# A change to a kernel

A Trainium2 kernel in Tile for eight cores. Each change is traced through the code before it is run; then its result is given, and at the end why.

## The inputs

From the reference program:

~~~python
kernel_name = 'mk_decoder_postln_d1_seqx_r4_303fdc'
~~~

The reference program's inputs, by name, type and shape, before any split over the cores:

~~~text
x: bfloat16 [32, 256, 256]
ctx_1024: bfloat16 [32, 256, 256]
L0_attn_Wq: bfloat16 [256, 256]
L0_attn_Wf: bfloat16 [256, 256]
L0_attn_Wi: bfloat16 [256, 256]
L0_attn_g_weight: bfloat16 [256]
L0_attn_Wo: bfloat16 [256, 256]
L0_xattn_w_kv: bfloat16 [256, 2048]
L0_xattn_w_q: bfloat16 [256, 1024]
L0_xattn_w_out1: bfloat16 [1024, 256]
L0_xattn_w_out2: bfloat16 [256, 256]
L0_xattn_gamma: bfloat16 [256]
L0_ffn_gate_w: bfloat16 [256, 8]
L0_ffn_gate_b: bfloat16 [8]
L0_ffn_w1: bfloat16 [8, 256, 512]
L0_ffn_b1: bfloat16 [8, 512]
L0_ffn_w2: bfloat16 [8, 512, 256]
L0_ffn_b2: bfloat16 [8, 256]
~~~

## The kernel

This version passes the check below.

~~~python
import contextlib
import numpy as np
from concourse import mybir
BF = mybir.dt.bfloat16
F32 = mybir.dt.float32
U16 = mybir.dt.uint16
I32 = mybir.dt.int32
A = mybir.ActivationFunctionType
OP = mybir.AluOpType
X = mybir.AxisListType.X
C_Q = 0.5 * 32 ** -0.5
LN_EPS = 1e-5
def input_shard_spec():
    s = (("core_a", "core_b", "hbm"), None, None)
    return {"x": s, "ctx_1024": s}
def level_masks():
    s = np.arange(32)[:, None]
    t = np.arange(32)[None, :]
    def lev(h):
        return (s // (2 * h) == t // (2 * h)) & ((s // h) % 2 == 0) & ((t // h) % 2 == 1)
    ms = [lev(1), lev(2), lev(4), lev(8) | lev(16)]
    return np.tile(np.stack(ms, axis=1).astype(np.uint16), (4, 1, 1))
def kernel(tc, ins, outs):
    nc = tc.nc
    V, S, G, T = nc.vector, nc.scalar, nc.gpsimd, nc.tensor
    out = outs[0]
    with contextlib.ExitStack() as es:
        cst = es.enter_context(tc.sbuf_pool(name="cst", bufs=1))
        wk = es.enter_context(tc.sbuf_pool(name="wk", bufs=2))
        sm = es.enter_context(tc.sbuf_pool(name="sm", bufs=4))
        ps = es.enter_context(tc.psum_pool(name="ps", bufs=1))
        body = es.enter_context(contextlib.ExitStack())
        body.enter_context(tc.block(schedule_with_timeline_sim=True))
        glst = contextlib.ExitStack()
        gl = glst.enter_context(tc.sbuf_pool(name="gl", bufs=1))
        NB = {"g": 4, "s": 2, "o": 2}
        def bank(tag, shape, dt=F32):
            return ps.tile(shape, dt, name="p" + tag, tag="p" + tag, bufs=NB[tag])
        def merge(*streams):
            live = [[t, i, t, n, g] for i, (t, n, g) in enumerate(streams)]
            while live:
                u = min(live, key=lambda u: (u[0], u[1]))
                try:
                    u[0] = u[2] + u[3] * next(u[4])
                except StopIteration:
                    live.remove(u)
        xt = cst.tile([128, 8, 256], BF, name="xt", tag="xt")
        ctx = cst.tile([128, 2050], BF, name="ctx")
        ct = ctx[:, 0:2048].rearrange("p (t d) -> p t d", d=256)
        wq1 = cst.tile([128, 2, 256], BF, name="wq1")
        wf1 = cst.tile([128, 2, 256], BF, name="wf1")
        wi1 = cst.tile([128, 2, 256], BF, name="wi1")
        wo1 = cst.tile([128, 2, 256], BF, name="wo1")
        wkv = gl.tile([128, 2, 2048], BF, name="wkv")
        wq2 = cst.tile([128, 2, 1024], BF, name="wq2")
        wu1 = cst.tile([128, 8, 256], BF, name="wu1")
        wu2 = cst.tile([128, 2, 256], BF, name="wu2")
        gw = cst.tile([128, 2], BF, name="gw")
        gam = cst.tile([128, 256], BF, name="gam")
        gtw = cst.tile([128, 2, 8], BF, name="gtw")
        gtb = cst.tile([128, 8], BF, name="gtb")
        b1r = cst.tile([32, 128], BF, name="b1r")
        b2r = cst.tile([8, 256], BF, name="b2r")
        mask = cst.tile([128, 4, 32], U16, name="mask")
        w1 = cst.tile([128, 8, 2, 512], BF, name="w1")
        w2 = cst.tile([128, 8, 4, 256], BF, name="w2")
        mt = nc.inline_tensor(level_masks().reshape(128, 128), name="lmask")
        def wload(eng, t, n):
            eng.dma_start(out=t[:], in_=ins[n].rearrange("(k p) n -> p k n", p=128))
        xs = ins["x"].rearrange("b (i p) d -> p (b i) d", p=128)
        cs = ins["ctx_1024"].rearrange("b (i p) d -> p (b i) d", p=128)
        nc.sync.dma_start(out=xt[:, 0:2], in_=xs[:, 0:2])
        wload(nc.scalar, wf1, "L0_attn_Wf")
        wload(nc.scalar, wq1, "L0_attn_Wq")
        wload(nc.sync, wi1, "L0_attn_Wi")
        nc.sync.dma_start(out=mask[:].rearrange("p a b -> p (a b)"), in_=mt[:])
        nc.sync.dma_start(out=xt[:, 2:4], in_=xs[:, 2:4])
        nc.sync.dma_start(out=ct[:, 0:4], in_=cs[:, 0:4])
        wload(nc.sync, wkv, "L0_xattn_w_kv")
        nc.sync.dma_start(out=xt[:, 4:8], in_=xs[:, 4:8])
        nc.sync.dma_start(out=ct[:, 4:8], in_=cs[:, 4:8])
        wload(nc.sync, wo1, "L0_attn_Wo")
        nc.sync.dma_start(out=gw[:], in_=ins["L0_attn_g_weight"].rearrange("(k p) -> p k", p=128))
        wload(nc.sync, wq2, "L0_xattn_w_q")
        wload(nc.sync, wu1, "L0_xattn_w_out1")
        wload(nc.sync, wu2, "L0_xattn_w_out2")
        nc.sync.dma_start(out=gam[:], in_=ins["L0_xattn_gamma"][:].partition_broadcast(128))
        wload(nc.sync, gtw, "L0_ffn_gate_w")
        nc.sync.dma_start(out=gtb[:], in_=ins["L0_ffn_gate_b"][:].partition_broadcast(128))
        nc.sync.dma_start(out=b1r[:], in_=ins["L0_ffn_b1"].rearrange("e (m p) -> (e m) p", p=128))
        nc.sync.dma_start(out=b2r[:], in_=ins["L0_ffn_b2"][:, :])
        for e in range(8):
            nc.sync.dma_start(out=w1[:, e], in_=ins["L0_ffn_w1"][e].rearrange("(k p) n -> p k n", p=128))
            nc.sync.dma_start(out=w2[:, e], in_=ins["L0_ffn_w2"][e].rearrange("(k p) n -> p k n", p=128))
        ident = cst.tile([128, 128], BF, name="ident")
        G.memset(ident[:], 0.0)
        G.affine_select(out=ident[:], in_=ident[:], compare_op=OP.not_equal, fill=1.0, base=0, pattern=[[-1, 128]], channel_multiplier=1)
        ones = cst.tile([128, 1], BF, name="ones")
        G.memset(ones[:], 1.0)
        hsel = cst.tile([128, 4], BF, name="hsel")
        i32 = cst.tile([128, 32], BF, name="i32")
        G.memset(i32[:], 0.0)
        G.memset(hsel[:], 0.0)
        for c in range(4):
            r = slice(c * 32, c * 32 + 32)
            G.memset(hsel[r, c:c + 1], 1.0)
            G.affine_select(out=i32[r], in_=i32[r], compare_op=OP.not_equal, fill=1.0, base=0, pattern=[[-1, 32]], channel_multiplier=1)
        mhalf = cst.tile([128, 8], F32, name="mhalf")
        G.memset(mhalf[:], -0.5)
        tie = cst.tile([128, 8], F32, name="tie")
        for e in range(8):
            G.memset(tie[:, e:e + 1], -e * 2.0 ** -22)
        V2 = [cst.tile([128, 4, 16, 65], BF, name=f"V2{g}") for g in range(2)]
        for g in range(2):
            G.memset(V2[g][:, :, :, 64:65], 1.0)
        kT = [cst.tile([128, 8, 512], BF, name=f"kT{g}") for g in range(2)]
        ATf = [gl.tile([128, 4, 4, 128], BF, name=f"ATf{i}") for i in range(2)]
        gwf = cst.tile([128, 2], F32, name="gwf")
        wo1g = cst.tile([128, 2, 256], BF, name="wo1g")
        b1c = cst.tile([128, 32], F32, name="b1c")
        def late_consts():
            V.tensor_copy(gwf[:], gw[:])
            for k in range(2):
                V.tensor_scalar(wo1g[:, k], wo1[:, k], gwf[:, k:k + 1], None, OP.mult)
            pb = bank("o", [128, 32], BF)
            T.transpose(pb[:], b1r[:], ident[0:32, 0:32])
            V.tensor_copy(b1c[:], pb[:])
        def rstd_of(dst, src, n):
            G.tensor_tensor(dst, src, mhalf[:, 0:n], OP.pow)
        def after(inst, anchor):
            if anchor is not None:
                dep = mybir.DependencyInfo(mybir.DependencyClass.NoSync, mybir.DependencyReason.DATA)
                tc.add_manual_dep(inst.ins, anchor.ins.name, dep, reason="queue order")
        def transposed(tag, src, dst, tt0, ntt, anchor=None):
            pt = bank(tag, [128, 2, ntt * 128], BF)
            for cb in range(2):
                for i in range(ntt):
                    after(T.transpose(pt[:, cb, i * 128:(i + 1) * 128], src[:, tt0 + i, cb * 128:(cb + 1) * 128], ident[:]), anchor)
            V.tensor_copy(dst, pt[:])
        rcp = cst.tile([128, 4, 4, 2, 4], F32, name="rcp")
        x1 = cst.tile([128, 8, 256], BF, name="x1")
        x2 = xt
        mine = ctx
        def layernorm_to(dst, y, tag, n=2):
            mv = sm.tile([128, n, 2], F32, name="mv", tag="mv" + tag)
            for i in range(n):
                st = sm.tile([128, 6], F32, name="st", tag="st" + tag)
                V.bn_stats(st[:], y(i))
                V.bn_aggr(mv[:, i], st[:])
            ve = sm.tile([128, n], F32, name="ve", tag="ve" + tag)
            V.tensor_scalar(ve[:], mv[:, :, 1], LN_EPS, None, OP.add)
            rs = sm.tile([128, n], F32, name="rs", tag="rs" + tag)
            rstd_of(rs[:], ve[:], n)
            for i in range(n):
                V.tensor_scalar(dst(i), y(i), mv[:, i, 0:1], rs[:, i:i + 1], OP.subtract, OP.mult)
        G.memset(mine[:, 2048:2050], 1.0)
        def kv_proj(g):
            cT = gl.tile([128, 2, 512], BF, name="cT")
            transposed("o", ct, cT[:], g * 4, 4)
            for hp in range(8):
                p = bank("s", [128, 512])
                for k in range(2):
                    T.matmul(p[:], wkv[:, k, hp * 128:(hp + 1) * 128], cT[:, k], start=k == 0, stop=k == 1)
                S.copy(kT[g][:, hp], p[:])
                yield (hp + 1) / 16
            for tt in range(4):
                for n in range(2):
                    p = bank("s", [128, 8, 64])
                    for k in range(2):
                        T.matmul(p[:].rearrange("p a b -> p (a b)"), cT[:, k, tt * 128:(tt + 1) * 128],
                                 wkv[:, k, 1024 + n * 512:1024 + (n + 1) * 512], start=k == 0, stop=k == 1)
                    S.copy(V2[g][:, tt, n * 8:(n + 1) * 8, 0:64], p[:])
                    yield (9 + tt * 2 + n) / 16
        def gla(g):
            N = 22
            xT = wk.tile([128, 2, 256], BF, name="xT", tag="xT", bufs=4)
            transposed("o", xt, xT[:], g * 2, 2)
            Q = gl.tile([128, 512], BF, name="Q", tag="Q", bufs=6)
            K = gl.tile([128, 512], BF, name="K", tag="K", bufs=6)
            a = gl.tile([128, 512], F32, name="a", tag="a", bufs=2)
            v = gl.tile([128, 2, 256], BF, name="v", tag="v", bufs=3)
            def project(w):
                p = bank("g", [128, 512])
                for hf in range(2):
                    for k in range(2):
                        T.matmul(p[:, hf * 256:hf * 256 + 256], w[:, k, hf * 128:(hf + 1) * 128], xT[:, k], start=k == 0, stop=k == 1)
                return p
            p = project(wf1)
            th = gl.tile([128, 512], F32, name="th", tag="th", bufs=3)
            S.activation(th[:], p[:], A.Tanh, scale=0.5)
            G.tensor_scalar(a[:], th[:], 0.5, 0.5, OP.mult, OP.add)
            V.tensor_scalar(K[:], th[:], -0.5, 0.5, OP.mult, OP.add)
            yield 1 / N
            p = project(wq1)
            tq = gl.tile([128, 512], F32, name="tq", tag="th", bufs=3)
            S.activation(tq[:], p[:], A.Tanh, scale=0.5)
            V.scalar_tensor_tensor(Q[:], tq[:], 1.0, p[:], OP.add, OP.mult)
            yield 2 / N
            p = bank("o", [128, 2, 256])
            for tt in range(2):
                for k in range(2):
                    T.matmul(p[:, tt], xT[:, k, tt * 128:(tt + 1) * 128], wi1[:, k], start=k == 0, stop=k == 1)
            S.copy(v[:], p[:])
            yield 3 / N
            AT32 = gl.tile([128, 4, 4, 32], BF, name="AT32", tag="AT32", bufs=3)
            af = ATf[g % 2]
            if g < 2:
                G.memset(af[:], 0.0)
            def pairs(p, hd, h):
                r = slice(hd * 32, hd * 32 + 32)
                for j in range(4):
                    for c in range(4):
                        t0 = j * 128 + c * 32
                        m, ta = (16, 16) if h == 16 else (32, 0)
                        T.matmul(p[c * 32:c * 32 + m, j, ta:32], K[r, t0:t0 + m], Q[r, t0 + ta:t0 + 32],
                                 start=True, stop=True, tile_position=(hd * 32, c * 32))
            def put(p, hd, li):
                V.copy_predicated(AT32[:, hd], mask[:, li].unsqueeze(1).to_broadcast([128, 4, 32]), p[:])
            def update(h, Q, K, Ah):
                n = 512 // (2 * h)
                Qn = gl.tile([128, 512], BF, name="Q", tag="Q", bufs=6)
                Kn = gl.tile([128, 512], BF, name="K", tag="K", bufs=6)
                q0, q1, k0, k1 = [u[:].rearrange("p (n two h) -> p n two h", two=2, h=h) for u in (Q, Qn, K, Kn)]
                Av = Ah.rearrange("p (n two) -> p n two", two=2)
                V.tensor_tensor(q1[:, :, 1], q0[:, :, 1], Av[:, :, 0].unsqueeze(2).to_broadcast([128, n, h]), OP.mult)
                G.tensor_tensor(k1[:, :, 0], k0[:, :, 0], Av[:, :, 1].unsqueeze(2).to_broadcast([128, n, h]), OP.mult)
                V.tensor_copy(q1[:, :, 0], q0[:, :, 0])
                S.copy(k1[:, :, 1], k0[:, :, 1])
                if h == 64:
                    return Qn, Kn, None
                A2 = gl.tile([128, n], F32, name="A2", tag=f"A{h}", bufs=2)
                G.tensor_tensor(A2[:], Av[:, :, 0], Av[:, :, 1], OP.mult)
                return Qn, Kn, A2[:]
            Qa = gl.tile([128, 512], BF, name="Q", tag="Q", bufs=6)
            W = [gl.tile([128, 512], BF, name="W", tag="W", bufs=3) for _ in range(2)]
            V.tensor_tensor(Qa[:], Q[:], a[:], OP.mult)
            V.tensor_tensor(W[0][:], Q[:], K[:], OP.mult)
            V.tensor_tensor(W[1][:, 0:511], K[:, 0:511], Qa[:, 1:512], OP.mult)
            G.memset(W[1][:, 511:512], 0.0)
            Q = Qa
            yield 4 / N
            pd = bank("g", [128, 2, 4, 4])
            for w in range(2):
                for j in range(4):
                    T.matmul(pd[:, w, :, j], W[w][:, j * 128:j * 128 + 128], hsel[:], start=True, stop=True)
            D0 = gl.tile([128, 16], BF, name="D0", tag="D0", bufs=2)
            S.copy(D0[:], pd[:, 0].rearrange("p a b -> p (a b)"))
            at32 = AT32[:].rearrange("p a b t -> p (a b) t")
            G.tensor_tensor(at32, i32[:].unsqueeze(1).to_broadcast([128, 16, 32]), D0[:].unsqueeze(2).to_broadcast([128, 16, 32]), OP.mult)
            V.copy_predicated(at32, mask[:, 0].unsqueeze(1).to_broadcast([128, 16, 32]),
                              pd[:, 1].rearrange("p a b -> p (a b)").unsqueeze(2).to_broadcast([128, 16, 32]))
            Q, K, Ah = update(1, Q, K, a[:])
            yield 5 / N
            for hd in range(4):
                p = bank("g", [128, 4, 32])
                pairs(p, hd, 2)
                put(p, hd, 1)
            Q, K, Ah = update(2, Q, K, Ah)
            yield 7 / N
            for hd in range(4):
                p = bank("g", [128, 4, 32])
                pairs(p, hd, 4)
                put(p, hd, 2)
            Q, K, Ah = update(4, Q, K, Ah)
            yield 9 / N
            pg = [bank("g", [128, 4, 32]) for _ in range(4)]
            for hd in range(4):
                pairs(pg[hd], hd, 8)
            Q, K, Ah = update(8, Q, K, Ah)
            for hd in range(4):
                pairs(pg[hd], hd, 16)
                put(pg[hd], hd, 3)
            Q, K, Ah = update(16, Q, K, Ah)
            yield 12 / N
            for c in range(4):
                r = slice(c * 32, c * 32 + 32)
                V.tensor_copy(af[r, :, :, c * 32:c * 32 + 32], AT32[r])
            yield 13 / N
            for hd in range(4):
                r = slice(hd * 32, hd * 32 + 32)
                p = bank("g", [128, 4, 32])
                for j in range(4):
                    for c in (0, 2):
                        t0 = j * 128 + c * 32
                        T.matmul(p[c * 32:c * 32 + 32, j], K[r, t0:t0 + 32], Q[r, t0 + 32:t0 + 64],
                                 start=True, stop=True, tile_position=(hd * 32, c * 32))
                for c in (0, 2):
                    r = slice(c * 32, c * 32 + 32)
                    S.copy(af[r, hd, :, (c + 1) * 32:(c + 2) * 32], p[r])
            Q, K, Ah = update(32, Q, K, Ah)
            yield 14 / N
            for hd in range(4):
                r = slice(hd * 32, hd * 32 + 32)
                p = bank("g", [64, 4, 64])
                for j in range(4):
                    t0 = j * 128
                    T.matmul(p[:, j], K[r, t0:t0 + 64], Q[r, t0 + 64:t0 + 128], start=True, stop=True, tile_position=(hd * 32, 0))
                S.copy(af[0:64, hd, :, 64:128], p[:])
            Q, K, Ah = update(64, Q, K, Ah)
            yield 15 / N
            if g == 0:
                late_consts()
            AT128 = gl.tile([128, 4, 2, 128], BF, name="AT128", tag="AT128", bufs=2)
            for hd in range(4):
                r = slice(hd * 32, hd * 32 + 32)
                p = bank("g", [128, 2, 128])
                for hf in range(2):
                    t0 = hf * 256
                    T.matmul(p[:, hf], K[r, t0:t0 + 128], Q[r, t0 + 128:t0 + 256], start=True, stop=True, tile_position=(hd * 32, 0))
                S.copy(AT128[:, hd], p[:])
            yield 16 / N
            oT = gl.tile([128, 2, 256], BF, name="oT", tag="oT", bufs=2)
            oq = gl.tile([128, 2, 256], BF, name="oq", tag="oq", bufs=1)
            p = bank("g", [128, 2, 256])
            for hf in range(2):
                def av(lo, hi, vt, rhs, start, stop):
                    for hd in range(4):
                        c0 = hf * 128 + hd * 32
                        T.matmul(p[hd * 32:hd * 32 + 32, hf, lo:hi], v[:, vt, c0:c0 + 32], rhs(hd), start=start, stop=stop,
                                 tile_position=(0, hd * 32))
                av(0, 128, 0, lambda hd: af[:, hd, hf * 2], True, True)
                av(128, 256, 1, lambda hd: af[:, hd, hf * 2 + 1], True, False)
                av(128, 256, 0, lambda hd: AT128[:, hd, hf], False, True)
            S.activation(oq[:], p[:], A.Square)
            V.tensor_copy(oT[:], p[:])
            yield 18 / N
            pss = bank("g", [128, 2])
            for i in range(2):
                for hf in range(2):
                    T.matmul(pss[:, i:i + 1], oq[:, hf, i * 128:(i + 1) * 128], ones[:], start=hf == 0, stop=hf == 1)
            ms = sm.tile([128, 2], F32, name="ms", tag="ms")
            V.tensor_scalar(ms[:], pss[:], 1.0 / 256, 1e-5 / C_Q ** 2, OP.mult, OP.add)
            rr = sm.tile([128, 2], F32, name="rr", tag="rr")
            rstd_of(rr[:], ms[:], 2)
            y = wk.tile([128, 2, 256], F32, name="y1", tag="y", bufs=2)
            p = bank("g", [128, 2, 256])
            for i in range(2):
                for hf in range(2):
                    T.matmul(p[:, i], oT[:, hf, i * 128:(i + 1) * 128], wo1g[:, hf], start=hf == 0, stop=hf == 1)
            for i in range(2):
                V.scalar_tensor_tensor(y[:, i], p[:, i], rr[:, i:i + 1], xt[:, g * 2 + i], OP.mult, OP.add)
            yield 20 / N
            layernorm_to(lambda i: x1[:, g * 2 + i], lambda i: y[:, i], "1")
            yield 1.0
        def guard():
            rv = rcp[:].rearrange("p a b c d -> p (a b c d)")
            ok = sm.tile([128, 128], F32, name="ok", tag="ok", bufs=1)
            V.tensor_scalar(ok[:], rv, 1e-20, None, OP.is_gt)
            V.scalar_tensor_tensor(ok[:], rv, 1e20, ok[:], OP.is_lt, OP.mult)
            V.tensor_reduce(mine[:, 2048:2049], ok[:], X, OP.min)
        def xattn(g, exact=False):
            N = 4 + 16 + 4
            done = 0
            kTb, V2b, bo = kT[g // 2], V2[g // 2], g % 2 * 256
            xT = wk.tile([128, 2, 256], BF, name="x1T", tag="xT", bufs=4)
            transposed("o", x1, xT[:], g * 2, 2)
            qT = wk.tile([128, 8, 256], BF, name="qT", tag="qT", bufs=2)
            for h2 in range(4):
                p = bank("s", [128, 2, 256])
                for j in range(2):
                    hp = h2 * 2 + j
                    for k in range(2):
                        T.matmul(p[:, j], wq2[:, k, hp * 128:(hp + 1) * 128], xT[:, k], start=k == 0, stop=k == 1)
                (S.copy if h2 % 2 else V.tensor_copy)(qT[:, h2 * 2:h2 * 2 + 2], p[:])
                done += 1
                yield done / N
            aT = wk.tile([128, 8, 256], BF, name="aT", tag="aT", bufs=2)
            att = [wk.tile([128, 16, 64], BF, name="att", tag="att", bufs=3) for _ in range(2)]
            for hq in range(4):
                po = [bank("o", [128, 4, 65]) for _ in range(2)]
                for h2 in range(2):
                    hp = hq * 2 + h2
                    if not exact:
                        pp = [bank("s", [128, 2, 256]) for e in range(2)]
                        for jt in range(2):
                            for e in range(2):
                                r = slice(e * 64, e * 64 + 64)
                                T.matmul(pp[e][:, jt], kTb[r, hp, bo + jt * 128:bo + jt * 128 + 128], qT[r, hp],
                                         start=True, stop=True)
                        P = []
                        for e in range(2):
                            P.append(wk.tile([128, 2, 256], BF, name="P", tag="P", bufs=4))
                            S.activation(P[e][:], pp[e][:], A.Exp, scale=0.125)
                        for e in range(2):
                            for it in range(2):
                                for jt in range(2):
                                    T.matmul(po[it][:, h2 * 2 + e], P[e][:, jt, it * 128:it * 128 + 128],
                                             V2b[:, g % 2 * 2 + jt, hp * 2 + e], start=jt == 0, stop=jt == 1)
                    for e in range(2) if exact else ():
                        r = slice(e * 64, e * 64 + 64)
                        for it in range(2):
                            pp = bank("s", [128, 256])
                            T.matmul(pp[:], qT[r, hp, it * 128:it * 128 + 128], kTb[r, hp, bo:bo + 256], start=True, stop=True)
                            mx = sm.tile([128, 1], F32, name="mx", tag="mx")
                            V.tensor_reduce(mx[:], pp[:], X, OP.max)
                            V.tensor_scalar(mx[:], mx[:], -0.125, None, OP.mult)
                            Pi = wk.tile([128, 256], BF, name="Pi", tag="P", bufs=4)
                            S.activation(Pi[:], pp[:], A.Exp, scale=0.125, bias=mx[:])
                            pt = bank("g", [128, 2, 128], BF)
                            for jt in range(2):
                                T.transpose(pt[:, jt], Pi[:, jt * 128:jt * 128 + 128], ident[:])
                            Pj = wk.tile([128, 2, 128], BF, name="Pj", tag="P", bufs=4)
                            V.tensor_copy(Pj[:], pt[:])
                            for jt in range(2):
                                T.matmul(po[it][:, h2 * 2 + e], Pj[:, jt], V2b[:, g % 2 * 2 + jt, hp * 2 + e],
                                         start=jt == 0, stop=jt == 1)
                done += 4
                for it in range(2):
                    rc = rcp[:, g, hq, it]
                    V.reciprocal(rc, po[it][:, :, 64])
                    V.tensor_tensor(att[it][:, hq * 4:hq * 4 + 4], po[it][:, :, 0:64],
                                    rc.unsqueeze(2).to_broadcast([128, 4, 64]), OP.mult)
                yield done / N
            for it in range(2):
                pt = bank("o", [128, 8, 128], BF)
                for kb in range(8):
                    T.transpose(pt[:, kb], att[it][:, kb * 2:kb * 2 + 2].rearrange("p a b -> p (a b)"), ident[:])
                V.tensor_copy(aT[:, :, it * 128:(it + 1) * 128], pt[:])
            if g == 3 and not exact:
                guard()
            done += 1
            yield done / N
            r1 = wk.tile([128, 2, 256], BF, name="r1", tag="r1", bufs=2)
            p = bank("s", [128, 2, 256])
            for m in range(2):
                for k in range(8):
                    T.matmul(p[:, m], wu1[:, k, m * 128:(m + 1) * 128], aT[:, k], start=k == 0, stop=k == 7)
            S.activation(r1[:], p[:], A.Relu)
            done += 1
            yield done / N
            y = wk.tile([128, 2, 256], F32, name="y2", tag="y", bufs=2)
            mv = sm.tile([128, 2, 2], F32, name="mv2", tag="mvx")
            ve = sm.tile([128, 2], F32, name="ve2", tag="vex")
            rs = sm.tile([128, 2], F32, name="rs2", tag="rsx")
            p = bank("o", [128, 2, 256])
            for i in range(2):
                for k in range(2):
                    T.matmul(p[:, i], r1[:, k, i * 128:(i + 1) * 128], wu2[:, k], start=k == 0, stop=k == 1)
            for i in range(2):
                st = sm.tile([128, 6], F32, name="st2", tag="stx")
                V.bn_stats(st[:], p[:, i])
                V.bn_aggr(mv[:, i], st[:])
            V.tensor_scalar(ve[:], mv[:, :, 1], 1e-5, None, OP.add)
            rstd_of(rs[:], ve[:], 2)
            for i in range(2):
                V.scalar_tensor_tensor(y[:, i], p[:, i], mv[:, i, 0:1], gam[:], OP.subtract, OP.mult)
            for i in range(2):
                V.scalar_tensor_tensor(y[:, i], y[:, i], rs[:, i:i + 1], x1[:, g * 2 + i], OP.mult, OP.add)
            layernorm_to(lambda i: x2[:, g * 2 + i], lambda i: y[:, i], "2")
            yield 1.0
        gated = {}
        spot = [None]
        def gate(g):
            xT = wk.tile([128, 2, 256], BF, name="x2T", tag="x2T", bufs=3)
            transposed("o", x2, xT[:], g * 2, 2, spot[0] if g == 3 else None)
            pl = bank("o", [128, 2, 8])
            for i in range(2):
                for k in range(2):
                    T.matmul(pl[:, i], xT[:, k, i * 128:(i + 1) * 128], gtw[:, k], start=k == 0, stop=k == 1)
            lg, lt, t8, ex, mk = [sm.tile([128, 2, 8], F32, name=n, tag=n) for n in ("lg", "lt", "t8", "ex", "mk")]
            sd = sm.tile([128, 2], F32, name="sd", tag="sd")
            w = sm.tile([128, 2, 8], F32, name="w", tag="w")
            wb = sm.tile([128, 2, 8], BF, name="wb", tag="wb")
            V.tensor_tensor(lg[:], pl[:], gtb[:].unsqueeze(1).to_broadcast([128, 2, 8]), OP.add)
            V.tensor_tensor(lt[:], lg[:], tie[:].unsqueeze(1).to_broadcast([128, 2, 8]), OP.add)
            for i in range(2):
                V.max(t8[:, i], lt[:, i])
            V.tensor_tensor(ex[:], lg[:], t8[:, :, 0:1].to_broadcast([128, 2, 8]), OP.subtract)
            S.activation(ex[:], ex[:], A.Exp)
            V.tensor_tensor(mk[:], lt[:], t8[:, :, 1:2].to_broadcast([128, 2, 8]), OP.is_ge)
            V.tensor_reduce(sd[:], ex[:], X, OP.add)
            V.reciprocal(sd[:], sd[:])
            V.tensor_tensor(ex[:], ex[:], mk[:], OP.mult)
            V.tensor_tensor(w[:], ex[:], sd[:].unsqueeze(2).to_broadcast([128, 2, 8]), OP.mult)
            V.tensor_copy(wb[:], w[:])
            pw = bank("o", [8, 2, 128], BF)
            for i in range(2):
                T.transpose(pw[:, i], wb[:, i], ident[:])
            wT = sm.tile([8, 2, 128], BF, name="wT", tag="wT")
            V.tensor_copy(wT[:], pw[:])
            gated[g] = xT, w, wT
            yield 1.0
        def moe(g):
            xT, w, wT = gated[g]
            acc = wk.tile([128, 2, 256], F32, name="acc", tag="acc", bufs=2)
            p = bank("o", [128, 2, 256])
            for i in range(2):
                T.matmul(p[:, i], wT[:, i], b2r[:], start=True, stop=True)
            V.tensor_tensor(acc[:], p[:], x2[:, g * 2:g * 2 + 2], OP.add)
            yield 0.02
            for e in range(8):
                hT = wk.tile([128, 4, 256], BF, name="hT", tag="hT", bufs=2)
                for m in range(4):
                    p = bank("g", [128, 256])
                    for k in range(2):
                        T.matmul(p[:], w1[:, e, k, m * 128:(m + 1) * 128], xT[:, k], start=k == 0, stop=k == 1)
                    bias = b1c[:, e * 4 + m:e * 4 + m + 1]
                    if m % 2 == 0:
                        S.activation(hT[:, m], p[:], A.Relu, bias=bias)
                    else:
                        V.tensor_scalar(hT[:, m], p[:], bias, 0.0, OP.add, OP.max)
                    yield 0.02 + 0.98 * (e * 6 + m + 1) / 48
                p = bank("so"[e % 2] if g == 3 else "g", [128, 2, 256])
                for i in range(2):
                    for k in range(4):
                        spot[0] = T.matmul(p[:, i], hT[:, k, i * 128:(i + 1) * 128], w2[:, e, k], start=k == 0, stop=k == 3)
                for i in range(2):
                    V.scalar_tensor_tensor(acc[:, i], p[:, i], w[:, i, e:e + 1], acc[:, i], OP.mult, OP.add)
                if e == 7:
                    layernorm_to(lambda i: mine[:, (g * 2 + i) * 256:(g * 2 + i + 1) * 256], lambda i: acc[:, i], "3")
                yield 0.02 + 0.98 * (e + 1) / 8
        merge((0, 30, gla(0)), (4, 24, kv_proj(0)), (10, 34, gla(1)), (22, 36, gla(2)), (28.1, 24, kv_proj(1)), (34, 36, gla(3)),
              (33, 18, xattn(0)), (46, 18, xattn(1)), (52, 1, gate(0)), (54, 28, moe(0)), (60, 20, xattn(2)), (65, 1, gate(1)),
              (72, 20, xattn(3)), (82, 26, moe(1)), (83, 1, gate(2)), (100, 1, gate(3)))
        glst.close()
        spans = [(0, 4), (4, 2), (6, 2)]
        evp = body.enter_context(tc.sbuf_pool(name="evp", bufs=1))
        width = [n * 256 for _, n in spans]
        width[-1] += 2
        every = [evp.tile([128, 8, w], BF, name=f"every{q}") for q, w in enumerate(width)]
        ov = out.rearrange("(r b) (i p) d -> p r (b i) d", r=8, p=128)
        def finish_stage():
            with tc.collective(replica_groups=[list(range(8))], shared_outs=[t[:] for t in every], sems=len(spans)) as cc:
                def ship(q):
                    c0 = spans[q][0] * 256
                    cc.remote_dma_broadcast_einops(every[q][:], mine[:, c0:c0 + width[q]], remote_sem=cc.sems[q], repeat="R p f -> S p R f")
                def land(q):
                    lo, n = spans[q]
                    cc.wait_inc(cc.sems[q], 16, acquire=[every[q][:]])
                    for t in range(n):
                        nc.sync.dma_start(out=ov[:, :, lo + t], in_=every[q][:, :, t * 256:(t + 1) * 256])
                ship(0)
                land(0)
                merge((0, 1, moe(2)))
                ship(1)
                merge((0, 1, moe(3)))
                ship(2)
                for q in range(1, len(spans)):
                    land(q)
        finish_stage()
        okm = sm.tile([128, 1], BF, name="okm", tag="okm", bufs=1)
        V.tensor_reduce(okm[:], every[-1][:, :, width[-1] - 2], X, OP.min)
        pk = bank("o", [1, 1])
        T.matmul(pk[:], okm[:], ones[:], start=True, stop=True)
        flag = sm.tile([1, 1], I32, name="flag", tag="flag", bufs=1)
        V.tensor_scalar(flag[:], pk[:], 127.5, None, OP.is_lt)
        unsafe = nc.values_load(flag[:], min_val=0, max_val=1)
        with tc.If(unsafe > 0, preferred_fallthrough_block=False):
            spot[0] = None
            for g in range(4):
                merge((0, 1, xattn(g, True)))
                merge((0, 1, gate(g)))
                if g < 2:
                    merge((0, 1, moe(g)))
            finish_stage()
~~~

## The check

Each version is built for the chip and then run in the instruction-level simulator with its race detector on. The run must end, and the outputs must be finite and agree with the reference within bounds. A version can fail by a data race, a semaphore race, a deadlock, NaN or inf, wrong values, a read of memory that it has not written, or a refusal by the build. The simulator fills memory that was never written with NaN and refuses most reads of bytes that still belong to an earlier tile. Tile gives a tile its slot at its first write; tiles of one tag take their slots in the order in which the code first writes them, while other ready work may be reordered; a deadlock over slots is found when the kernel is built.

## Change 1, to the kernel above

~~~diff
--- before.py
+++ after.py
@@ -364,8 +364,8 @@
                 (S.copy if h2 % 2 else V.tensor_copy)(qT[:, h2 * 2:h2 * 2 + 2], p[:])
                 done += 1
                 yield done / N
-            aT = wk.tile([128, 8, 256], BF, name="aT", tag="aT", bufs=2)
-            att = [wk.tile([128, 16, 64], BF, name="att", tag="att", bufs=3) for _ in range(2)]
+            aT = wk.tile([128, 8, 256], BF, name="aT", tag="aT", bufs=1)
+            att = [wk.tile([128, 16, 64], BF, name="att", tag="att", bufs=4) for _ in range(2)]
             for hq in range(4):
                 po = [bank("o", [128, 4, 65]) for _ in range(2)]
                 for h2 in range(2):
@@ -509,9 +509,9 @@
                 if e == 7:
                     layernorm_to(lambda i: mine[:, (g * 2 + i) * 256:(g * 2 + i + 1) * 256], lambda i: acc[:, i], "3")
                 yield 0.02 + 0.98 * (e + 1) / 8
-        merge((0, 30, gla(0)), (4, 24, kv_proj(0)), (10, 34, gla(1)), (22, 36, gla(2)), (28.1, 24, kv_proj(1)), (34, 36, gla(3)),
-              (33, 18, xattn(0)), (46, 18, xattn(1)), (52, 1, gate(0)), (54, 28, moe(0)), (60, 20, xattn(2)), (65, 1, gate(1)),
-              (72, 20, xattn(3)), (82, 26, moe(1)), (83, 1, gate(2)), (100, 1, gate(3)))
+        merge((0, 30, gla(0)), (4, 24, kv_proj(0)), (3, 34, gla(1)), (31, 32, gla(2)), (28.1, 24, kv_proj(1)), (34, 34, gla(3)),
+              (36, 26, xattn(0)), (48, 26, xattn(1)), (63, 1, gate(0)), (66, 28, moe(0)), (66, 20, xattn(2)), (76, 1, gate(1)),
+              (77, 20, xattn(3)), (88, 1, gate(2)), (94, 28, moe(1)), (99, 1, gate(3)))
         glst.close()
         spans = [(0, 4), (4, 2), (6, 2)]
         evp = body.enter_context(tc.sbuf_pool(name="evp", bufs=1))
~~~

### Trace

1. The hunks in order.
- `aT`: `bufs=2` to `bufs=1` (pool `wk`, SBUF, 4096 B per slot). `att`: `bufs=3` to `bufs=4` (2048 B per slot).
- The `merge(...)` table: starts and lengths of gla(1..3), xattn(0..3), both moe and all gate streams change. This alters only code order, touching shared tags and the buffers x1, xt/x2, ATf and ctx/mine.

2. Space: `wk` loses 4096 B and gains 2048 B, so it shrinks.

3. Merge rule: `u[0] = u[2] + u[3] * next(u[4])`, so a segment runs at the key of the preceding yield.
- Final segments of gla (key after 20/22): gla(0) 27.3, gla(1) 3+30.9=33.91, gla(2) 60.1, gla(3) 64.9.
- xattn segments sit at done/24. xattn(0): hq at 40.3, 44.7, 49, 53.3; `aT` 57.7; wu1 58.75; last 59.8. xattn(1): hq 52.3 to 65.3; 69.67; 70.75; 71.8. xattn(2): hq 69.33 to 79.3; 82.67; 83.5; 84.3. xattn(3): hq 80.3 to 90.3; 93.67; 94.5; 95.3.

4. Is any producer now coded after its consumer?
- x1: xattn(0) at 36 > 27.3; xattn(1) at 48 > 33.9; xattn(2) at 66 > 60.1; xattn(3) at 77 > 64.9.
- kT/V2: kv_proj(0) ends at 26.5, kv_proj(1) at 50.6, before 36 and 66.
- x2: gate(0) 63 > 59.8; gate(1) 76 > 71.8; gate(2) 88 > 84.3; gate(3) 99 > 95.3.
- `gated`: moe(0) at 66 after 63, moe(1) at 94 after 76.
- `late_consts` runs at 30·15/22=20.5; gla(1) reads wo1g at 30.8. Every write precedes its read.

5. Does single-slot `aT` hold two live tiles? It lives from the transpose copies to the wu1 matmuls: 57.7–58.75, 69.67–70.75, 82.67–83.5, 93.67–94.5. These are disjoint, and the repair branch runs one xattn at a time. One slot suffices.

6. `att`, two tiles per stream: xattn(0) 40.3–57.7, xattn(1) 52.3–69.67, xattn(2) 69.33–82.67, xattn(3) 80.3–93.67. At 69.33 xattn(1) still holds two and xattn(2) takes two: four. At 80.3 again four. Four slots exist, so this closes with none spare. `qT`: 36–53.3, 48–65.3, 66–79.3, 77–90.3, never above two.

7. Do gla streams collide on `oq` (one slot, alive across the 18/N yield)? Write/read keys: 21.8/24.5, 27.7/30.8, 54.3/57.2, 58.7/61.8. Disjoint.
- `W`, three slots, two per stream, across 4/N: 4.1–5.5, 7.6–9.2, 35.4–36.8, 38.6–40.2. Disjoint.
- `Q`/`K`, six slots: `update` holds old and new, one per stream across a yield; with two streams at most three.
- `a`, two slots: gla(0) to 5.5 and gla(1) 3–9.2 give two; the later pair gives two.
- `y`, two slots: at 59.8 gla(2)'s y1 (57.2–60.1) and xattn(0)'s y2 give two; gla(3)'s begins at 61.8.

8. ATf[1] is shared by gla(1) and gla(3), whose nominal spans overlap (37 against 34). gla(1) reads `af` in the segment at 27.7; gla(3) first writes it at 34+34·12/22=52.5. ATf[0]: gla(0) reads at 21.8, gla(2) writes after 48. The code orders them, and Tile's access tracking keeps that order.

9. `x2T`, three slots, first written by gates at 63, 76, 88, 99. moe(0)'s last expert segment is at 66+28·0.959=92.9, so gate(0)'s tile is dead before 99. At 88: tiles 0,1,2; at 99: tiles 1,2,3. Three each time. `acc` and `hT`: moe(1) begins after moe(0). `w` and `wT` have four slots for four gates.

10. PSUM tags g, s, o: no bank remains live across a yield. The peaks, four `pg` banks in one gla segment and two `po` in one xattn segment, stay inside a segment, so interleaving adds none.

11. Gate(3)'s anchor: moe(1) e=0 issues its w2 matmuls at 96.85, before 99, so `spot[0]` is set and the edge points backwards; no cycle.

12. mine aliases ctx: moe(0) writes columns 0:512 near 92.9, while cT transposes read ct at 28.1 at the latest. `ship(0)` follows the whole merge; semaphores and lands are unchanged.

13. Every same-tag count fits its slots in code order, and first writes keep that order, so the earliest pending instruction can always get a slot. The riskiest access is xattn(2)'s first `att` write at 69.33 with xattn(1) still live, closed by `bufs=4`. The forecast is a pass.

Verdict before the run: it passes the check (chance of passing: 90 in 100).

### Result

The version passed the check.

## Why change 1 passed

A near version deadlocked:

~~~text
concourse.bass_interp.DeadlockException: Deadlock detected!
Tile att_2480 (needed by I-2522, InstTensorTensor from kernel.py::411) is waiting for a slot of tag 'att' (without tag= or offset=, a tile's tag is its name) of pool 'wk' (bufs=3); all of that tag's slots are held by att_1660, att_1661, att_2479.
Tile po_2773 (needed by I-2774, InstMatmult from kernel.py::417) is waiting for a slot of tag 'po' (without tag= or offset=, a tile's tag is its name) of pool 'ps' (bufs=2); all of that tag's slots are held by po_2482, po_2698.
If the tiles on a line above must be live at the same time, raise bufs= for their tag or give some of them another tag.
[cut]
~~~

From that version to this one:

~~~diff
--- before.py
+++ after.py
@@ -365,6 +365,6 @@
                 done += 1
                 yield done / N
-            aT = wk.tile([128, 8, 256], BF, name="aT", tag="aT", bufs=2)
-            att = [wk.tile([128, 16, 64], BF, name="att", tag="att", bufs=3) for _ in range(2)]
+            aT = wk.tile([128, 8, 256], BF, name="aT", tag="aT", bufs=1)
+            att = [wk.tile([128, 16, 64], BF, name="att", tag="att", bufs=4) for _ in range(2)]
             for hq in range(4):
                 po = [bank("o", [128, 4, 65]) for _ in range(2)]
~~~

The riskiest place is the tag `att` under the new schedule. By the merge keys, xattn(1) holds two `att` tiles from its first `hq` segment at 52.3 until its transposes at 69.67, while xattn(2) first writes both of its own in the segment at 69.33. Four tiles are then live, and `bufs=4` gives each a slot. The same happens earlier, at 52.3, when xattn(1) first writes its pair while xattn(0) keeps its own until 57.67, and again at 80.3, when xattn(3) first writes its pair while xattn(2) keeps its own until 82.67.

The near version differs from this one only in `bufs=3` for `att` and `bufs=2` for `aT`. Its message names the first tag: `att_2480` waits while `att_1660`, `att_1661` and `att_2479` hold all three slots. By the merge keys the first overlap in code order is the one at 52.3, so the first two are xattn(0)'s pair, the older stream's, and `att_2479` is xattn(1)'s first tile, the newer stream's. The newer stream's second tile cannot be written, so its `po` bank is not released. The message shows both `po` slots held and a third `po` tile waiting. The older pair is released only after its transposes, and the waiting `po_2773` is their `pt` bank (line 417 is six lines below the `att` write at 411), so the wait closes on itself.

The single `aT` slot is safe because its uses, 57.7–58.75, 69.67–70.75, 82.67–83.5 and 93.67–94.5, do not overlap. The deciding rule, slots taken at first write in code order per tag, comes from the check's description.

On a chip. No chip run of this version is shown, and a pass in the simulator leaves that open.

The trace in hindsight. The forecast was right. Step 6 decided it: it found four live `att` tiles at 69.33 and at 80.3 against `bufs=4`, "none spare", and the near version's deadlock at three slots confirms that count. It missed the first overlap, from 52.3 to 57.7, where xattn(0) and xattn(1) already hold four tiles; that is where the near version stopped, so step 13's choice of 69.33 as the riskiest write came one overlap late. The count of four is the same there. Step 5's disjoint `aT` intervals recount correctly.

Step 10 holds: `po` banks are obtained and consumed within one segment, though the near version shows they join the cycle once `att` starves.

Step 7 holds in "with two streams at most three": across a yield each stream keeps one `Q` and one `K`, and a running `update` adds one of each, so three holds for `Q` in `update`; before the 4/N yield the code makes `Qa` beside `Q`, again three. The number stands. The pass settles the slot doubts for `Q`, `W`, `y` and `x2T`.

To carry over. When a change moves the start times of streams that share a pool tag, count the tiles of that tag live at each overlap, from first write to last access, and compare with `bufs`.
